# A change to a kernel

A Trainium2 kernel in raw Bass. Each change is traced through the code before it is run; then its result is given, and at the end why.

## The inputs

The reference program's inputs, by name, type and shape:

~~~text
L0_attn_x: float32 [16, 256, 128]
L0_attn_W1: float32 [128, 128]
L0_attn_b1: float32 [128]
L0_attn_W2: float32 [128, 128]
L0_attn_b2: float32 [128]
L0_attn_Wg: float32 [3072, 128]
L0_attn_bg: float32 [3072]
L0_attn_Wo: float32 [128, 1024]
L0_attn_bo: float32 [128]
L0_ffn_keys: float32 [16, 128]
L0_ffn_w1: float32 [16, 512, 128]
L0_ffn_b1: float32 [16, 512]
L0_ffn_w2: float32 [16, 128, 512]
L0_ffn_b2: float32 [16, 128]
L0_ffn_rw: float32 [16, 128]
L0_ffn_rb: float32 [16]
L1_attn_Wq: float32 [128, 128]
L1_attn_Wk: float32 [128, 128]
L1_attn_Wv: float32 [128, 128]
L1_attn_Wo: float32 [128, 128]
L1_attn_bo: float32 [128]
L1_attn_Aq: float32 [16, 128]
L1_attn_Bq: float32 [128, 16]
L1_attn_Ak: float32 [16, 128]
L1_attn_Bk: float32 [128, 16]
L1_attn_Av: float32 [16, 128]
L1_attn_Bv: float32 [128, 16]
L1_attn_Ao: float32 [16, 128]
L1_attn_Bo: float32 [128, 16]
L1_ffn_wf: float32 [128, 128]
L1_ffn_uf: float32 [128, 128]
L1_ffn_bf: float32 [128]
L1_ffn_wi: float32 [128, 128]
L1_ffn_ui: float32 [128, 128]
L1_ffn_bi: float32 [128]
L1_ffn_wc: float32 [128, 128]
L1_ffn_uc: float32 [128, 128]
L1_ffn_bc: float32 [128]
L1_ffn_wo: float32 [128, 128]
L1_ffn_uo: float32 [128, 128]
L1_ffn_bo: float32 [128]
L1_ffn_in_c: float32 [128]
~~~

## The kernel

This version passes the check below. Parts that the changes do not touch are left out, as marked.

~~~python
import concourse.bass as bass
from concourse import mybir
from contextlib import ExitStack
DT = mybir.dt
fp32, bf16, i32, u32 = DT.float32, DT.bfloat16, DT.int32, DT.uint32
ACT = mybir.ActivationFunctionType
ALU = mybir.AluOpType
B, N, D = 16, 256, 128
TOK = B * N
TT = N // 128
H, DH = 16, 64
PAIRS = H // 2
WINDOW = 64
SCALE0 = DH ** -0.5
E, TOPK, F = 16, 4, 512
FC = F // 128
H1, DH1 = 16, 8
SCALE1 = DH1 ** -0.5
RANK, LORA = 16, 1.0 / 16
NPART = 3
MROW = 64
NMAX = NPART * H // 2
BIG = 1.0e30
EPS = 1e-5
GT = 128
CAP = TOK + GT
DUMMY = E * CAP
NT = (TOK * TOPK + E * (GT - 1)) // GT
TURN = 8
NT += -NT % TURN
ROWS = DUMMY + GT
WA = F + FC
WB = FC * D + D
WCOLS = WA + WB
def batch_loop(eng, front, end, back, body):
    for b in range(front):
        body(b)
    with eng.Fori(front, end) as b:
        body(b)
    for b in range(end, end + back):
        body(b)
class Tally:
    FULL = 3
    def __init__(self, offsets):
        self.offsets = offsets
    def before(self, b, k=0):
        if not isinstance(b, int):
            n = len(self.offsets)
            return n * b + (self.before(self.FULL) - n * self.FULL + k)
        takes_place = [(c, n, any(0 <= c + o < B for o in offs)) for c in range(-3, b + 1) for n, offs in enumerate(self.offsets)]
        return sum(t for c, n, t in takes_place if (c, n) < (b, k))
def attention_loop(eng, body):
    for b in range(-3, 3):
        body(b, b % 3)
    with eng.Fori(0, 3) as i:
        for k in range(3):
            body(3 * i + (3 + k), k)
    for b in range(B - 4, B + 2):
        body(b, b % 3)
# ... lines 60 to 75 left out
def build(nc, t, out):
    ctx = ExitStack()
    with ctx:
        def sb(name, shape, dt=fp32, c=ctx):
            return c.enter_context(nc.sbuf_tensor(name, shape, dt))
        def sem(name):
            return ctx.enter_context(nc.semaphore(name))
        psum = ctx.enter_context(nc.psum_tensor("psum", [128, 8 * 512], fp32))
# ... lines 84 to 87 left out
        posf_all = sb("posf_all", [128, B * TT * TOPK])
        pos_all = sb("pos_all", [128, B * TT * TOPK], u32)
        gate_all = sb("gate_all", [128, B, TT * TOPK])
        count = sb("count", [128, E])
        first_row = sb("first_row", [128, E])
# ... lines 93 to 95 left out
        delta = sb("delta", [128, E])
        tile_no = sb("tile_no", [128, 2])
        past = sb("past", [128, E])
        skip = sb("skip", [128, E])
        ended = sb("ended", [128, 2, E])
        before_e = sb("before_e", [128, 2, E])
        tile_e = sb("tile_e", [128, 2])
        tile_s = sb("tile_s", [128, 2])
        used = sb("used", [128, 2])
        plan2 = sb("plan2", [128, 2, 2], i32)
        pad_at = sb("pad_at", [128, E], i32)
        plan = sb("plan", [1, 512], i32)
        zrow = sb("zrow", [128, D])
        minus_half = sb("minus_half", [128, 8])
# ... lines 110 to 121 left out
        V = sb("V", [128, TT, H * DH], c=a)
# ... lines 123 to 125 left out
        P = sb("P", [128, 2, TT, 2, N], c=a)
        rowsum = sb("rowsum", [128, 2, 4], c=a)
        rinv = sb("rinv", [128, 2, 4], c=a)
        PT = sb("PT", [128, 2, 2, 2 * N], c=a)
        OT = sb("OT", [128, 2, N], c=a)
# ... lines 131 to 166 left out
        cw = sb("cw", [128, 4, D])
        cwqk = sb("cwqk", [128, 2, D])
# ... lines 169 to 177 left out
        qst = [sb("qst0", [128, H, N], bf16), sb("qst1", [128, H, N], bf16),
               spare[:, 2 * B * N:2 * B * N + H * N // 2].bitcast(bf16).rearrange("q (h n) -> q h n", h=H)]
        kst = [sb("kst0", [128, H, N], bf16), sb("kst1", [128, H, N], bf16),
               spare[:, 2 * B * N + H * N // 2:2 * B * N + H * N].bitcast(bf16).rearrange("q (h n) -> q h n", h=H)]
        shift = qst[0][:, :, :].rearrange("q h n -> q (h n)").bitcast(fp32).rearrange("q (n e) -> q n e", e=E)
        v32 = sb("v32", [128, 3, TT, H, 32])
# ... lines 184 to 195 left out
        posc = sb("posc", [128, 2, TT * TOPK // 2], u32)
        gcur = sb("gcur", [128, 3, TT * TOPK])
# ... lines 198 to 201 left out
        parts = sb("parts", [128, NPART, 2 * N], bf16)
# ... lines 203 to 205 left out
        mrow = sb("mrow", [NMAX, 2, N], bf16)
# ... lines 207 to 223 left out
        UP = [psum[:, 0:1024], psum[:, 1024:2048]]
        TI, DN = [bank[4], bank[7]], [bank[5], bank[6]]
        S0, S1, PTA, PTB, OTB, J, Y, M = bank
        xs = nc.dram_tensor("xs", (ROWS, D), fp32, kind="Internal").ap()
        ys = nc.dram_tensor("ys", (NT * GT, D), fp32, kind="Internal").ap()
        qkd = nc.dram_tensor("qkd", (2, NPART, 128, N), bf16, kind="Internal").ap()
        zeros = nc.dram_tensor("zeros", (NMAX * H1, D), fp32, kind="Internal").ap()
        plan_d = nc.dram_tensor("plan_d", (128, 4), i32, kind="Internal").ap()
        names = """w_in xT_in0 xT_in1 xT_in2 xT_in3 wg_in rest_in x_in wall_in cst cst2 went_on hA_mm hA_act hB_mm h_ready
            qk_mm q_ev k_ev v_mm v_ev hv_ready
            scores shifted_ready exps rinv_ready pn_ready pn1_ready pt_mm ptA_ev ptB_ev pv_mm ot_ev wo_mm yT_ev
            m_y var_ready pow_ready x1c_ready m_x x1T_ready m_l mask_ready m_r pos_ready xsq_ready x1_kept scat exp_w top_ready
            ksq_ready rmat_ready a_done plan_ready zrow_ready plan_out plan_in pad_in
            b2_mm xg_in0 xg_in1 xg_in2 xg_in3 tin_mm xgT_ready wA_ready wB_ready up_mm hid_ready dn_mm yrow_ready ys_out
            cw_in lora_mm c_set cleared mrow_in to_full to_free st_full exps1 s_full max_done pv_full o_free full0 full1 free0 free1 a1_ready parts_ready
            qkd_out stk zeros_out nm_ready x2_ready x2_kept x3_ready x3_kept gate_act scan_done
# ... lines 240 to 245 left out
        def is_batch(b, off):
            return 0 <= b + off < B if isinstance(b, int) else True
        def need(eng, name, n):
            if not isinstance(n, int) or n > 0:
                eng.wait_ge(s[name], n)
        def need_alone(eng, name, n):
            if not isinstance(n, int) or n > 0:
                eng.wait_ge(s[name], n)
                eng.sem_inc(s["went_on"], 1)
        GROUPS = B // 4
        def has(b, off):
            return 0 <= b + off < B if isinstance(b, int) else True
        PRODUCTS = [(0, 0), (0, 1), (0, 2), (1, 0), (1, 1), (2, 0)]
        NSTK = len(PRODUCTS) + NPART + 1
        TMB, TOT, WO, GB, TX = (0, 0), (0, 1), (0, 2), (0, 3), (0, 4)
        QK, VP, GA, TMA = (1, 0), (1, 1), (1, 2), (1, 3)
        tally = [Tally([(0,), (-1,), (-1,), (-2,), (3, -1)]), Tally([(2,), (1,), (-2,), (1,)])]
        ST = psum[:, 0:1024]
        SB = [bank[2], bank[3], bank[4]]
        OB, TO, MIS = bank[5][:, 0:N], bank[5][:, N:2 * N], [bank[6], bank[7]]
        def shared(use):
            return MIS[use[0]]
        def need_full(eng, b, use):
            need(eng, f"full{use[0]}", tally[use[0]].before(b, use[1] + 1))
        def need_free(eng, b, use, done=0):
# ... lines 271 to 273 left out
        def quad(b, p):
            return (-1, 3) if p < 2 else (0, p // 2 - 1)
        def is_tile(i, p, off):
            return 0 <= TURN * i + p + off < NT if isinstance(i, int) else True
        def pad(eng, e):
            at = eng.value_load(pad_at[0:1, e:e + 1], min_val=0, max_val=DUMMY) if e < E else DUMMY
            eng.dma_start(xs[bass.ds(at, GT), :], zrow[:, :]).then_inc(s["pad_in"], 16)
        block = ctx.enter_context(nc.Block())
        NCH = TOK // 512
        @block.sync
        def _(sp):
            def load(dst, src, signal):
                dst = dst[:, :, :] if len(dst.shape) == 3 else dst[:, :]
                sp.dma_start(dst, t[src]).then_inc(s[signal], 16)
# ... lines 288 to 293 left out
                load(dst, src, "rest_in")
            sp.dma_start(x_all[:, :, :], t["x"].rearrange("(n p) d -> p n d", p=128)).then_inc(s["x_in"], 16)
            load(wall[:, :, 0:WA + FC * D + 1], "wall", "wall_in")
            sp.wait_ge(s["wo_mm"], PAIRS * B)
            for dst, src in ((cw, "cw"), (lora_a, "lora_a"), (lora_b, "lora_b"), (gw, "gw"), (gu, "gu"), (gcol, "gcol"), (bo1, "bo1"), (bo2, "bo2")):
                load(dst, src, "cw_in")
            sp.wait_ge(s["zrow_ready"], 1)
            for k in range(0, NMAX * H1, 128):
                sp.dma_start(zeros[k:k + 128, :], zrow[:, :]).then_inc(s["zeros_out"], 16)
            sp.wait_ge(s["plan_ready"], 1)
            sp.dma_start(plan_d, plan2[:, :, :].rearrange("q k c -> q (k c)")).then_inc(s["plan_out"], 16)
            sp.wait_ge(s["zrow_ready"], 1)
            for e in range(3):
                pad(sp, e)
            sp.wait_ge(s["plan_out"], 16)
            sp.dma_start(plan[:, :], plan_d.rearrange("(o t) c -> o (t c)", o=1)).then_inc(s["plan_in"], 16)
            for e in range(3, E // 2):
                pad(sp, e)
            sp.wait_ge(s["plan_in"], 16)
            sp.wait_ge(s["pad_in"], 16 * (E + 1))
            sp.wait_ge(s["a_done"], 4)
            def row_of(n):
                at = 2 * n + 1
# ... lines 317 to 331 left out
                        load_rows(n + 4, p % 4)
                    if p % 2 == 1 and is_tile(i, p, -5):
                        store_rows(n - 5, (p - 5) % 4)
            batch_loop(sp, 2, NT // TURN - 1, 2, body)
            sp.wait_ge(s["ys_out"], 8 * NT)
            def attention(b, par):
                if has(b, 0):
                    spread_maxima(b, TMB, par, 1)
                if has(b, 2):
                    load = (par + 2) % 3
                    need_alone(sp, "parts_ready", b + 3)
                    need_alone(sp, "stk", 16 * NSTK * (b + 2))
                    for w in range(2):
                        sp.dma_start(qkd[w].rearrange("a r n -> r a n"), parts[:, :, w * N:(w + 1) * N]).then_inc(s["qkd_out"], 16)
                    need_alone(sp, "qkd_out", 32 * (b + 3))
                    need_alone(sp, "st_full", 8 * b)
                    rows = qkd.rearrange("w a (d h) n -> w (a d) h n", h=H1)
                    n = 0
                    for qa in range(NPART):
                        count = NPART - qa
                        sp.dma_start(kst[load][DH1 * n:DH1 * (n + count), :, :], rows[1, 0:DH1 * count, :, :]).then_inc(s["stk"], 16)
                        for k in range(count):
                            sp.dma_start(qst[load][DH1 * (n + k):DH1 * (n + k + 1), :, :], rows[0, DH1 * qa:DH1 * (qa + 1), :, :]).then_inc(s["stk"], 16)
                        n += count
                    sp.dma_start(qst[load][MROW:MROW + NMAX, :, :], no_maxima).then_inc(s["stk"], 16)
                if has(b, 1):
                    spread_maxima(b, TMA, (par + 1) % 3, 0)
            def spread_maxima(b, use, slot, half):
                need_alone(sp, f"free{use[0]}", tally[use[0]].before(b, use[1] + 1))
                hh = H1 // 2
                sp.dma_start(qst[slot][MROW:MROW + NMAX, half * hh:half * hh + hh, :],
                             mrow[:, half, :].rearrange("q (o n) -> q o n", o=1).to_broadcast([NMAX, hh, N])).then_inc(s["mrow_in"], 16)
            no_maxima = zeros.bitcast(bf16).rearrange("(q h) n -> q h n", h=H1)
            sp.wait_ge(s["zeros_out"], 16 * NMAX * H1 // 128)
            sp.wait_ge(s["cleared"], 2)
            attention_loop(sp, attention)
# ... lines 368 to 379 left out
        def _(pool):
# ... lines 381 to 404 left out
            def body(b):
                for p in range(8):
# ... lines 407 to 415 left out
                    if p < 4 and is_batch(b, -2):
                        if p == 0:
                            need_alone(pool, "pos_ready", b - 1)
                        for k in (2 * p, 2 * p + 1):
                            nc.gpsimd.indirect_dma_start(
                                out=xs, out_offset=bass.IndirectOffsetOnAxis(pos[:, k:k + 1], 0),
                                in_=x1c[:, k // TOPK, :], in_offset=None).then_inc(s["scat"], 16)
# ... lines 423 to 434 left out
            def clear(k):
                g.drain()
                g.memset(qst[k][:, :, :].rearrange("q h n -> q (h n)").bitcast(fp32), 0.0)
                g.memset(kst[k][:, :, :].rearrange("q h n -> q (h n)").bitcast(fp32), 0.0)
            def select_rows():
                rows = kst[0][MROW:MROW + NMAX, :, :]
                g.drain()
                for half in range(2):
                    r = rows[:, half * H1 // 2:(half + 1) * H1 // 2, :]
                    for k in range(NPART):
                        g.affine_select(out=r, in_=r, compare_op=ALU.not_equal, fill=1.0, base=-k * H1 // 2,
                                        pattern=[[-1, H1 // 2], [0, N]], channel_multiplier=1)
                        g.drain()
            def select_copy(k):
                g.drain()
                g.tensor_copy(kst[k][MROW:MROW + NMAX, :, :].rearrange("q h n -> q (h n)").bitcast(fp32),
                              kst[0][MROW:MROW + NMAX, :, :].rearrange("q h n -> q (h n)").bitcast(fp32))
            npos = B * TT * TOPK
            pool.wait_ge(s["plan_ready"], 2)
            for e in range(E):
                g.tensor_scalar(shift[:, :, e], posf_all[:, :], first_row[:, e:e + 1], delta[:, e:e + 1], ALU.is_ge, ALU.mult)
            g.drain()
            at = posf_all[:, :].rearrange("q (n o) -> q n o", o=1)
            w = E // 2
            while w:
                g.tensor_tensor(shift[:, :, 0:w], shift[:, :, 0:w], shift[:, :, w:2 * w], ALU.add)
                g.drain()
                w //= 2
            g.tensor_tensor(at, at, shift[:, :, 0:1], ALU.add)
            g.drain()
            g.tensor_copy(pos_all[:, :], posf_all[:, :])
            g.drain()
            for k in range(2):
                clear(k)
            select_rows()
            select_copy(1)
            g.drain()
            g.memset(v32[:, :, :, :, :], 0.0)
            g.drain()
            g.memset(v32[:, :, :, :, DH1:DH1 + 1], 1.0).then_inc(s["cleared"], 1)
            pool.wait_ge(s["wB_ready"], NT)
            clear(2)
            select_copy(2)
            g.drain().then_inc(s["cleared"], 1)
            pool.wait_ge(s["ys_out"], 8 * NT)
            def fetch(b, par, half):
                if has(b, 5):
                    slot, count = (par + 2) % 3, TT * TOPK // 2
                    need_alone(pool, f"yk_in{half}", 16 * count * (b + 5))
                    if half == 0:
                        need_alone(pool, "comb_done", b + 3)
                        g.tensor_copy(gcur[:, slot, :], gate_all[:, bass.ds(b + 5, 1), :].rearrange("q o k -> q (o k)")).then_inc(s["gates_in"], 1)
                    first = bass.ds((b + 5) * TT * TOPK + count * half, count)
                    g.tensor_copy(posc[:, half, :], pos_all[:, first]).then_inc(s["posc_ready"], 1)
                    need_alone(pool, "posc_ready", 2 * (b + 5) + (half + 1))
                    for n in range(count):
                        g.indirect_dma_start(out=yk[:, slot, count * half + n, :], out_offset=None, in_=ys,
                                             in_offset=bass.IndirectOffsetOnAxis(posc[:, half, n:n + 1], 0)).then_inc(s[f"yk_in{half}"], 16)
            def deviations(b):
                if has(b, 3) or has(b, -1):
                    n = TT * (has(b, 3) + has(b, -1))
                    need_alone(pool, "var2_ready", b + 4)
                    g.tensor_tensor(rstd2[:, 0, 0:n], ve2[:, 0, 0:n], minus_half[:, 0:n], ALU.pow).then_inc(s["pow2_ready"], 1)
            def keep(b):
                if has(b, -1):
                    need(pool, "x3_ready", b)
                    g.tensor_copy(x_all[:, bass.ds((b - 1) * TT, TT), :], x3c[:, :, :]).then_inc(s["x3_kept"], 1)
                if has(b, 3):
                    need_alone(pool, "x2_ready", b + 4)
                    g.tensor_tensor(x_all[:, bass.ds((b + 3) * TT, TT), :], x2c[:, :, :],
                                    bo1[:, :].rearrange("q (o d) -> q o d", o=1).to_broadcast([128, TT, D]), ALU.add).then_inc(s["x2_kept"], 1)
            def combine(b, par):
                if has(b, 4):
                    need_alone(pool, "weighed", 2 * (b + 5))
                    y4 = yk[:, (par + 1) % 3, :, :].rearrange("q (i k) d -> q i k d", i=TT)
                    g.tensor_tensor(y4[:, :, 0:2, :], y4[:, :, 0:2, :], y4[:, :, 2:4, :], ALU.add)
                    g.drain()
                    g.tensor_tensor(acc, y4[:, :, 0, :], y4[:, :, 1, :], ALU.add)
                    g.drain()
                    g.tensor_tensor(acc, acc, x_all[:, bass.ds((b + 4) * TT, TT), :], ALU.add).then_inc(s["comb_done"], 1)
# ... lines 515 to 533 left out
                new_state(b)
                fetch(b, par, 1)
            pool.sem_inc(s["x3_kept"], 1)
            for b in range(-5, 2):
                outputs(b, b % 3)
            with pool.Fori(0, 3) as i:
                for k in range(3):
# ... lines 541 to 547 left out
        def _(pe):
# ... lines 549 to 698 left out
            def tiles(i):
                for p in range(TURN):
                    n, two = TURN * i + p, p % 2
                    if is_tile(i, p, 0):
                        need(pe, "xgT_ready", n + 1)
                        need(pe, "wA_ready", n + 1)
                        need(pe, "hid_ready", 4 * n - 4)
                        for f in range(FC):
                            at = (f // 2) * 512 + (f % 2) * GT
                            mm(UP[two][:, at:at + GT], wA[:, p % 4, f * 128:(f + 1) * 128], xgT[:, p % 4, :], start=True, stop=True).then_inc(s["up_mm"], 1)
                    if is_tile(i, p, 2):
                        rows_in(n + 2, (p + 2) % 4, 16 * (i * (TURN // 4) + (p + 2) // 4) + 16)
                    if is_tile(i, p, -2):
                        m = (p - 2) % 4
                        need(pe, "hid_ready", 4 * n - 4)
                        need(pe, "wB_ready", n - 1)
                        need(pe, "yrow_ready", n - 3)
                        for f in range(FC):
                            last = mm(DN[two][:, 0:D], hid[:, m, f, :], wB[:, m, f * D:(f + 1) * D], start=(f == 0), stop=(f == FC - 1))
                        last.then_inc(s["dn_mm"], 1)
            batch_loop(pe, 2, NT // TURN - 1, 2, tiles)
            pe.wait_ge(s["c_set"], 1)
            pe.wait_ge(s["cleared"], 2)
            def attention(b, par):
                nxt = (par + 1) % 3
                for p in range(8):
# ... lines 725 to 785 left out
                        for it in range(TT):
                            last = mm(shared(WO)[:, it * D:(it + 1) * D], oT[:, it * 128:(it + 1) * 128], cw[:, 3, :], start=True, stop=True)
                        last.then_inc(s[f"full{WO[0]}"], 1)
                    if p == 7 and (has(b, 3) or has(b, -1)):
                        need_free(pe, b, TX)
                        if has(b, 3):
                            need(pe, "x2_ready", b + 4)
# ... lines 793 to 796 left out
                            for it in range(TT):
                                last = nc.tensor.transpose(shared(TX)[:, N + it * 128:N + (it + 1) * 128], x3c[:, it, :], ident[:, :])
                        last.then_inc(s[f"full{TX[0]}"], 1)
                    scores(b, p, nxt)
            def scores(b, p, nxt):
                if not has(b, 1):
                    return
                if p == 0:
                    need(pe, "stk", 16 * NSTK * (b + 2))
                for h in (2 * p, 2 * p + 1):
                    need(pe, "max_done", H1 * (b + 1) + (h - 2))
                    for it in range(TT):
                        last = mm(SB[(nxt + h) % 3][:, it * N:(it + 1) * N], qst[nxt][:, h, it * 128:(it + 1) * 128],
                                  kst[nxt][:, h, :], start=True, stop=True)
                    last.then_inc(s["s_full"], 1)
# ... lines 812 to 869 left out
        def _(act):
# ... lines 871 to 931 left out
                act.wait_ge(s["b2_mm"], k + 4)
                sc.copy(wall[:, k:k + 4, WA + FC * D:WCOLS], psum[:, k * D:(k + 4) * D].rearrange("q (e d) -> q e d", e=4))
            act.drain().then_inc(s["a_done"], 1)
            act.wait_ge(s["plan_ready"], 1)
            act.wait_ge(s["zrow_ready"], 1)
            for e in range(E // 2, E + 1):
                pad(act, e)
            act.wait_ge(s["a_done"], 4)
            def tiles(i):
                for p in range(TURN):
                    n, two = TURN * i + p, p % 2
                    if is_tile(i, p, 0):
                        need(act, "dn_mm", n - 3)
                        for f in range(FC):
                            at = (f // 2) * 512 + (f % 2) * GT
                            need(act, "up_mm", 4 * n + (2 * (f // 2) + 2))
                            sc.activation(hid[:, p % 4, f, :], UP[two][:, at:at + GT], ACT.Gelu, bias=wA[:, p % 4, F + f:F + f + 1]).then_inc(s["hid_ready"], 1)
            batch_loop(act, 2, NT // TURN - 1, 2, tiles)
            def attention(b, par):
                for p in range(8):
                    off, j = quad(b, p)
                    if has(b, 0):
                        need(act, "st_full", 8 * b + p + 1)
                        need(act, "pv_full", 4 * b + (p // 2 - 1))
                        sc.activation(pc[:, p % 4, :, :, :].rearrange("q h j n -> q (h j n)"), ST, ACT.Exp, scale=SCALE1).then_inc(s["exps1"], 1)
                    if p % 2 == 0 and has(b, off):
                        need(act, "pv_full", 4 * b + p // 2)
                        need(act, "to_full", 4 * b + (p // 2 - 1))
                        sc.activation(oTc[:, :], OB, ACT.Copy).then_inc(s["o_free"], 1)
                    if p == 2 and has(b, -1):
                        need_full(act, b, TOT)
                        sc.activation(oT[:, :], shared(TOT)[:, 0:N], ACT.Copy).then_inc(s[f"free{TOT[0]}"], 1)
                    if p == 3 and has(b, 1):
                        need_full(act, b, VP)
                        for jt in range(TT):
                            last = sc.activation(v32[:, (par + 1) % 3, jt, :, 0:DH1], shared(VP)[:, jt * D:(jt + 1) * D].rearrange("q (h d) -> q h d", h=H1), ACT.Copy)
                        last.then_inc(s[f"free{VP[0]}"], 1)
                    if p == 1 and has(b, 0):
                        maxima_row(b, TMB, 1)
                    if p == 1 and has(b, 2):
                        need_full(act, b, QK)
                        need(act, "qkd_out", 32 * (b + 2))
                        sc.activation(parts[:, 0, :], shared(QK)[:, :], ACT.Copy).then_inc(s["a1_ready"], 1)
                    if p == 4 and has(b, -2):
                        need_full(act, b, GA)
                        sc.activation(tf[:, :], shared(GA)[:, 0:N], ACT.Tanh, bias=gcol[:, 0:1], scale=0.5)
                        sc.activation(ti[:, :], shared(GA)[:, N:2 * N], ACT.Tanh, bias=gcol[:, 1:2], scale=0.5).then_inc(s[f"free{GA[0]}"], 1)
                    if p == 6 and has(b, -2):
                        need_full(act, b, GB)
                        sc.activation(tg[:, :], shared(GB)[:, 0:N], ACT.Tanh, bias=gcol[:, 2:3]).then_inc(s["gate_act"], 1)
                        sc.activation(xo_all[:, bass.ds((b - 2) * TT, TT), :].rearrange("q i d -> q (i d)"), shared(GB)[:, N:2 * N], ACT.Copy).then_inc(s[f"free{GB[0]}"], 1)
                    if p == 5 and has(b, 1):
                        maxima_row(b, TMA, 0)
                    if p in (5, 6) and has(b, 3) and has(b, 4):
                        if not (isinstance(b, int) and b == -3):
                            weigh(b, par, p - 5)
                    if p == 7 and (has(b, 3) or has(b, -1)):
                        need_full(act, b, TX)
                        if has(b, 3):
                            last = sc.activation(x2T[:, par, :], shared(TX)[:, 0:N], ACT.Copy)
                        if has(b, -1):
                            last = sc.activation(x3T[:, :], shared(TX)[:, N:2 * N], ACT.Copy)
                        last.then_inc(s[f"free{TX[0]}"], 1)
                    if p == 7 and isinstance(b, int) and b == -3:
                        for half in range(2):
                            weigh(b, par, half)
            def weigh(b, par, half):
                slot, count = (par + 1) % 3, TT * TOPK // 2
                need(act, f"yk_in{half}", 16 * count * (b + 5))
                need(act, "gates_in", b + 5)
                for n in range(count * half, count * half + count):
                    last = sc.activation(yk[:, slot, n, :], yk[:, slot, n, :], ACT.Identity, scale=gcur[:, slot, n:n + 1])
                last.then_inc(s["weighed"], 1)
            def maxima_row(b, use, half):
                need_full(act, b, use)
                sc.activation(mrow[:, half, :], shared(use).bitcast(bf16)[0:NMAX, 0:N], ACT.Copy).then_inc(s[f"free{use[0]}"], 1)
            for half in range(2):
                weigh(-4, -4 % 3, half)
            attention_loop(act, attention)
            for c in range(GROUPS):
# ... lines 1012 to 1020 left out
        def _(dve):
# ... lines 1022 to 1027 left out
            v.tensor_scalar(first_row[:, :], first_row[:, :], 16.0, None, ALU.mult).then_inc(s["rmat_ready"], 1)
            dve.wait_ge(s["ksq_ready"], 1)
            v.tensor_tensor(rconst[:, :], rconst[:, :], M[:, 0:E], ALU.subtract).then_inc(s["rmat_ready"], 1)
# ... lines 1031 to 1162 left out
            v.tensor_tensor(tile_s[:, :], tile_s[:, :], used[:, :], ALU.mult)
            v.drain()
            v.tensor_scalar(plan2[:, :, 1], tile_s[:, :], float(DUMMY), None, ALU.add)
            v.tensor_tensor(skip[:, :], count[:, :], first_row[:, :], ALU.add)
            v.drain()
            v.tensor_copy(pad_at[:, :], skip[:, :])
            v.drain().then_inc(s["plan_ready"], 1)
            v.tensor_tensor(past[:, :], ncum[:, :], ntile[:, :], ALU.subtract)
            v.drain()
# ... lines 1172 to 1174 left out
            v.tensor_tensor(delta[:, 1:E], past[:, 1:E], past[:, 0:E - 1], ALU.subtract).then_inc(s["plan_ready"], 1)
            dve.wait_ge(s["lora_mm"], 1)
            for k in range(2):
                v.scalar_tensor_tensor(cwqk[:, k, :].rearrange("q (d h) -> q h d", h=H1), MIS[1][:, k * D:(k + 1) * D].rearrange("q (h d) -> q h d", h=H1), LORA,
                                       cw[:, k, :].rearrange("q (h d) -> q h d", h=H1), ALU.mult, ALU.add)
            v.scalar_tensor_tensor(cw[:, 2:4, :], MIS[1][:, 2 * D:4 * D].rearrange("q (k d) -> q k d", k=2), LORA, cw[:, 2:4, :], ALU.mult, ALU.add)
            v.drain().then_inc(s["c_set"], 1)
            dve.wait_ge(s["wall_in"], 16)
# ... lines 1183 to 1193 left out
            def weights_A(e, par):
                v.tensor_copy(wA[:, par, :], wall[:, bass.ds(e, 1), 0:WA].rearrange("q o c -> q (o c)")).then_inc(s["wA_ready"], 1)
# ... lines 1196 to 1205 left out
            def tiles(i):
                for p in range(TURN):
                    n, q = TURN * i + p, (p + 2) % 4
                    if is_tile(i, p, 2):
                        e = expert_of(n + 2)
                        need(dve, "hid_ready", 4 * n - 4)
                        weights_A(e, q)
                        need(dve, "up_mm", 4 * n - 4)
                        rows_T(n + 2, q)
                    if is_tile(i, p, -2):
                        m = (p - 2) % 4
                        need(dve, "dn_mm", n - 1)
                        need(dve, "ys_out", 16 * ((n - 4) // 2) if isinstance(n, int) else 8 * TURN * i + (16 * ((p - 4) // 2)))
                        v.tensor_tensor(yrow[:, m, :], DN[p % 2][:, 0:D], wB[:, m, FC * D:FC * D + D], ALU.add).then_inc(s["yrow_ready"], 1)
                    if is_tile(i, p, 2):
                        need(dve, "yrow_ready", n - 1)
                        weights_B(e, q)
            batch_loop(dve, 2, NT // TURN - 1, 2, tiles)
            def row_maxima(b, p, par):
                if not has(b, 1):
                    return
# ... lines 1227 to 1339 left out
    for dst, src in (("w1T", "attn_W1"), ("w2T", "attn_W2"), ("wgT", "attn_Wg"), ("keysT", "ffn_keys"), ("rwT", "ffn_rw")):
# ... lines 1341 to 1363 left out
def kernel(**inputs):
# ... lines 1365 to 1369 left out
    t = {k[3:]: nc.dram_tensor(k, v.shape, my.dt.float32, kind="ExternalInput").ap() for k, v in arrays.items()}
    out = nc.dram_tensor("out", (TOK, D), my.dt.float32, kind="ExternalOutput").ap()
# ... lines 1372 to 1375 left out
~~~

## The check

Each version is built for the chip and then run in the instruction-level simulator with its race detector on. The run must end, and the outputs must be finite and agree with the reference within bounds. A version can fail by a data race, a semaphore race, a deadlock, NaN or inf, wrong values, a read of memory that it has not written, or a refusal by the build. The simulator fills memory that was never written with NaN and refuses most reads of bytes that still belong to an earlier tile.

## Change 1, to the kernel above

~~~diff
--- before.py
+++ after.py
@@ -1,3 +1,4 @@
+import itertools
 import concourse.bass as bass
 from concourse import mybir
 from contextlib import ExitStack
@@ -96,14 +97,12 @@
         delta = sb("delta", [128, E])
         tile_no = sb("tile_no", [128, 2])
         past = sb("past", [128, E])
-        skip = sb("skip", [128, E])
         ended = sb("ended", [128, 2, E])
         before_e = sb("before_e", [128, 2, E])
         tile_e = sb("tile_e", [128, 2])
         tile_s = sb("tile_s", [128, 2])
         used = sb("used", [128, 2])
         plan2 = sb("plan2", [128, 2, 2], i32)
-        pad_at = sb("pad_at", [128, E], i32)
         plan = sb("plan", [1, 512], i32)
         zrow = sb("zrow", [128, D])
         minus_half = sb("minus_half", [128, 8])
@@ -226,14 +225,14 @@
         S0, S1, PTA, PTB, OTB, J, Y, M = bank
         xs = nc.dram_tensor("xs", (ROWS, D), fp32, kind="Internal").ap()
         ys = nc.dram_tensor("ys", (NT * GT, D), fp32, kind="Internal").ap()
-        qkd = nc.dram_tensor("qkd", (2, NPART, 128, N), bf16, kind="Internal").ap()
+        qkd = nc.dram_tensor("qkd", (2, 2, NPART, 64, N), bf16, kind="Internal").ap()
         zeros = nc.dram_tensor("zeros", (NMAX * H1, D), fp32, kind="Internal").ap()
         plan_d = nc.dram_tensor("plan_d", (128, 4), i32, kind="Internal").ap()
         names = """w_in xT_in0 xT_in1 xT_in2 xT_in3 wg_in rest_in x_in wall_in cst cst2 went_on hA_mm hA_act hB_mm h_ready
             qk_mm q_ev k_ev v_mm v_ev hv_ready
             scores shifted_ready exps rinv_ready pn_ready pn1_ready pt_mm ptA_ev ptB_ev pv_mm ot_ev wo_mm yT_ev
             m_y var_ready pow_ready x1c_ready m_x x1T_ready m_l mask_ready m_r pos_ready xsq_ready x1_kept scat exp_w top_ready
-            ksq_ready rmat_ready a_done plan_ready zrow_ready plan_out plan_in pad_in
+            ksq_ready rmat_ready a_done plan_ready zrow_ready plan_out plan_in filled
             b2_mm xg_in0 xg_in1 xg_in2 xg_in3 tin_mm xgT_ready wA_ready wB_ready up_mm hid_ready dn_mm yrow_ready ys_out
             cw_in lora_mm c_set cleared mrow_in to_full to_free st_full exps1 s_full max_done pv_full o_free full0 full1 free0 free1 a1_ready parts_ready
             qkd_out stk zeros_out nm_ready x2_ready x2_kept x3_ready x3_kept gate_act scan_done
@@ -275,9 +274,6 @@
             return (-1, 3) if p < 2 else (0, p // 2 - 1)
         def is_tile(i, p, off):
             return 0 <= TURN * i + p + off < NT if isinstance(i, int) else True
-        def pad(eng, e):
-            at = eng.value_load(pad_at[0:1, e:e + 1], min_val=0, max_val=DUMMY) if e < E else DUMMY
-            eng.dma_start(xs[bass.ds(at, GT), :], zrow[:, :]).then_inc(s["pad_in"], 16)
         block = ctx.enter_context(nc.Block())
         NCH = TOK // 512
         @block.sync
@@ -294,6 +290,16 @@
                 load(dst, src, "rest_in")
             sp.dma_start(x_all[:, :, :], t["x"].rearrange("(n p) d -> p n d", p=128)).then_inc(s["x_in"], 16)
             load(wall[:, :, 0:WA + FC * D + 1], "wall", "wall_in")
+            sp.wait_ge(s["zrow_ready"], 1)
+            rows = xs[0:DUMMY, :].rearrange("(e r) d -> r e d", e=E)
+            nothing = zrow[:, :].rearrange("q (o d) -> q o d", o=1).to_broadcast([128, E, D])
+            for c in range(CAP // 128):
+                if c % 2 == 0 and c > 0:
+                    sp.wait_ge(s["filled"], 16 * c)
+                if c >= 4:
+                    sp.wait_ge(s["wo_mm"], PAIRS * (c // 2 - 1))
+                sp.dma_start(rows[128 * c:128 * c + 128, :, :], nothing).then_inc(s["filled"], 16)
+            sp.dma_start(xs[DUMMY:ROWS, :], zrow[:, :]).then_inc(s["filled"], 16)
             sp.wait_ge(s["wo_mm"], PAIRS * B)
             for dst, src in ((cw, "cw"), (lora_a, "lora_a"), (lora_b, "lora_b"), (gw, "gw"), (gu, "gu"), (gcol, "gcol"), (bo1, "bo1"), (bo2, "bo2")):
                 load(dst, src, "cw_in")
@@ -302,15 +308,10 @@
                 sp.dma_start(zeros[k:k + 128, :], zrow[:, :]).then_inc(s["zeros_out"], 16)
             sp.wait_ge(s["plan_ready"], 1)
             sp.dma_start(plan_d, plan2[:, :, :].rearrange("q k c -> q (k c)")).then_inc(s["plan_out"], 16)
-            sp.wait_ge(s["zrow_ready"], 1)
-            for e in range(3):
-                pad(sp, e)
             sp.wait_ge(s["plan_out"], 16)
             sp.dma_start(plan[:, :], plan_d.rearrange("(o t) c -> o (t c)", o=1)).then_inc(s["plan_in"], 16)
-            for e in range(3, E // 2):
-                pad(sp, e)
             sp.wait_ge(s["plan_in"], 16)
-            sp.wait_ge(s["pad_in"], 16 * (E + 1))
+            sp.wait_ge(s["filled"], 16 * (CAP // 128 + 1))
             sp.wait_ge(s["a_done"], 4)
             def row_of(n):
                 at = 2 * n + 1
@@ -332,36 +333,30 @@
                         load_rows(n + 4, p % 4)
                     if p % 2 == 1 and is_tile(i, p, -5):
                         store_rows(n - 5, (p - 5) % 4)
-            batch_loop(sp, 2, NT // TURN - 1, 2, body)
+            for i in range(NT // TURN):
+                body(i)
             sp.wait_ge(s["ys_out"], 8 * NT)
             def attention(b, par):
-                if has(b, 0):
-                    spread_maxima(b, TMB, par, 1)
                 if has(b, 2):
                     load = (par + 2) % 3
                     need_alone(sp, "parts_ready", b + 3)
                     need_alone(sp, "stk", 16 * NSTK * (b + 2))
                     for w in range(2):
-                        sp.dma_start(qkd[w].rearrange("a r n -> r a n"), parts[:, :, w * N:(w + 1) * N]).then_inc(s["qkd_out"], 16)
-                    need_alone(sp, "qkd_out", 32 * (b + 3))
+                        for e in range(2):
+                            sp.dma_start(qkd[w, e].rearrange("a r n -> r a n"), parts[64 * e:64 * e + 64, :, w * N:(w + 1) * N]).then_inc(s["qkd_out"], 16)
+                    need_alone(sp, "qkd_out", 64 * (b + 3))
                     need_alone(sp, "st_full", 8 * b)
-                    rows = qkd.rearrange("w a (d h) n -> w (a d) h n", h=H1)
+                    rows = [qkd[w].rearrange("e a (d h) n -> (a d) e (h n)", h=H1 // 2) for w in range(2)]
+                    q, k = [x[load].rearrange("q (e h) n -> q e (h n)", e=2) for x in (qst, kst)]
                     n = 0
                     for qa in range(NPART):
                         count = NPART - qa
-                        sp.dma_start(kst[load][DH1 * n:DH1 * (n + count), :, :], rows[1, 0:DH1 * count, :, :]).then_inc(s["stk"], 16)
-                        for k in range(count):
-                            sp.dma_start(qst[load][DH1 * (n + k):DH1 * (n + k + 1), :, :], rows[0, DH1 * qa:DH1 * (qa + 1), :, :]).then_inc(s["stk"], 16)
+                        sp.dma_start(k[DH1 * n:DH1 * (n + count), :, :], rows[1][0:DH1 * count, :, :]).then_inc(s["stk"], 16)
+                        for m in range(count):
+                            sp.dma_start(q[DH1 * (n + m):DH1 * (n + m + 1), :, :], rows[0][DH1 * qa:DH1 * (qa + 1), :, :]).then_inc(s["stk"], 16)
                         n += count
-                    sp.dma_start(qst[load][MROW:MROW + NMAX, :, :], no_maxima).then_inc(s["stk"], 16)
-                if has(b, 1):
-                    spread_maxima(b, TMA, (par + 1) % 3, 0)
-            def spread_maxima(b, use, slot, half):
-                need_alone(sp, f"free{use[0]}", tally[use[0]].before(b, use[1] + 1))
-                hh = H1 // 2
-                sp.dma_start(qst[slot][MROW:MROW + NMAX, half * hh:half * hh + hh, :],
-                             mrow[:, half, :].rearrange("q (o n) -> q o n", o=1).to_broadcast([NMAX, hh, N])).then_inc(s["mrow_in"], 16)
-            no_maxima = zeros.bitcast(bf16).rearrange("(q h) n -> q h n", h=H1)
+                    sp.dma_start(q[MROW:MROW + NMAX, :, :], no_maxima).then_inc(s["stk"], 16)
+            no_maxima = zeros.bitcast(bf16).rearrange("(e q h) n -> q e (h n)", e=2, h=H1 // 2)
             sp.wait_ge(s["zeros_out"], 16 * NMAX * H1 // 128)
             sp.wait_ge(s["cleared"], 2)
             attention_loop(sp, attention)
@@ -416,6 +411,7 @@
                     if p < 4 and is_batch(b, -2):
                         if p == 0:
                             need_alone(pool, "pos_ready", b - 1)
+                            need_alone(pool, "filled", 32 * (b - 1))
                         for k in (2 * p, 2 * p + 1):
                             nc.gpsimd.indirect_dma_start(
                                 out=xs, out_offset=bass.IndirectOffsetOnAxis(pos[:, k:k + 1], 0),
@@ -436,58 +432,78 @@
                 g.drain()
                 g.memset(qst[k][:, :, :].rearrange("q h n -> q (h n)").bitcast(fp32), 0.0)
                 g.memset(kst[k][:, :, :].rearrange("q h n -> q (h n)").bitcast(fp32), 0.0)
-            def select_rows():
-                rows = kst[0][MROW:MROW + NMAX, :, :]
-                g.drain()
-                for half in range(2):
-                    r = rows[:, half * H1 // 2:(half + 1) * H1 // 2, :]
-                    for k in range(NPART):
-                        g.affine_select(out=r, in_=r, compare_op=ALU.not_equal, fill=1.0, base=-k * H1 // 2,
-                                        pattern=[[-1, H1 // 2], [0, N]], channel_multiplier=1)
-                        g.drain()
             def select_copy(k):
                 g.drain()
                 g.tensor_copy(kst[k][MROW:MROW + NMAX, :, :].rearrange("q h n -> q (h n)").bitcast(fp32),
                               kst[0][MROW:MROW + NMAX, :, :].rearrange("q h n -> q (h n)").bitcast(fp32))
             npos = B * TT * TOPK
             pool.wait_ge(s["plan_ready"], 2)
+            tile = itertools.count(1)
+            def next_tile():
+                pool.wait_ge(s["wA_ready"], next(tile))
             for e in range(E):
-                g.tensor_scalar(shift[:, :, e], posf_all[:, :], first_row[:, e:e + 1], delta[:, e:e + 1], ALU.is_ge, ALU.mult)
-            g.drain()
+                for half in (slice(0, npos // 2), slice(npos // 2, npos)):
+                    next_tile()
+                    g.tensor_scalar(shift[:, half, e], posf_all[:, half], first_row[:, e:e + 1], delta[:, e:e + 1], ALU.is_ge, ALU.mult)
             at = posf_all[:, :].rearrange("q (n o) -> q n o", o=1)
             w = E // 2
             while w:
-                g.tensor_tensor(shift[:, :, 0:w], shift[:, :, 0:w], shift[:, :, w:2 * w], ALU.add)
                 g.drain()
+                step = min(npos, 256 // w)
+                for n in range(0, npos, step):
+                    next_tile()
+                    g.tensor_tensor(shift[:, n:n + step, 0:w], shift[:, n:n + step, 0:w], shift[:, n:n + step, w:2 * w], ALU.add)
                 w //= 2
+            g.drain()
+            next_tile()
             g.tensor_tensor(at, at, shift[:, :, 0:1], ALU.add)
             g.drain()
             g.tensor_copy(pos_all[:, :], posf_all[:, :])
             g.drain()
             for k in range(2):
-                clear(k)
-            select_rows()
-            select_copy(1)
+                for x in (qst[k], kst[k]):
+                    for h in range(0, H1, 4):
+                        next_tile()
+                        g.memset(x[:, h:h + 4, :].rearrange("q h n -> q (h n)").bitcast(fp32), 0.0)
+            rows = [kst[k][MROW:MROW + NMAX, :, :] for k in range(2)]
+            for h in range(0, H1 // 2, 2):
+                r = rows[0][:, h:h + 2, :]
+                for k in range(NPART):
+                    g.drain()
+                    next_tile()
+                    g.affine_select(out=r, in_=r, compare_op=ALU.not_equal, fill=1.0, base=-k * H1 // 2 - h,
+                                    pattern=[[-1, 2], [0, N]], channel_multiplier=1)
+            for dst in (rows[0][:, H1 // 2:H1, :], rows[1][:, 0:H1 // 2, :], rows[1][:, H1 // 2:H1, :]):
+                for h in range(0, H1 // 2, 4):
+                    g.drain()
+                    next_tile()
+                    g.tensor_copy(dst[:, h:h + 4, :].rearrange("q h n -> q (h n)").bitcast(fp32),
+                                  rows[0][:, h:h + 4, :].rearrange("q h n -> q (h n)").bitcast(fp32))
             g.drain()
-            g.memset(v32[:, :, :, :, :], 0.0)
+            for k in range(3):
+                for it in range(TT):
+                    next_tile()
+                    g.memset(v32[:, k, it, :, :], 0.0)
             g.drain()
+            next_tile()
             g.memset(v32[:, :, :, :, DH1:DH1 + 1], 1.0).then_inc(s["cleared"], 1)
             pool.wait_ge(s["wB_ready"], NT)
             clear(2)
             select_copy(2)
             g.drain().then_inc(s["cleared"], 1)
             pool.wait_ge(s["ys_out"], 8 * NT)
-            def fetch(b, par, half):
+            def fetch(b, par, half, begin=0, end=TT * TOPK // 2):
                 if has(b, 5):
                     slot, count = (par + 2) % 3, TT * TOPK // 2
-                    need_alone(pool, f"yk_in{half}", 16 * count * (b + 5))
-                    if half == 0:
-                        need_alone(pool, "comb_done", b + 3)
-                        g.tensor_copy(gcur[:, slot, :], gate_all[:, bass.ds(b + 5, 1), :].rearrange("q o k -> q (o k)")).then_inc(s["gates_in"], 1)
-                    first = bass.ds((b + 5) * TT * TOPK + count * half, count)
-                    g.tensor_copy(posc[:, half, :], pos_all[:, first]).then_inc(s["posc_ready"], 1)
-                    need_alone(pool, "posc_ready", 2 * (b + 5) + (half + 1))
-                    for n in range(count):
+                    if begin == 0:
+                        need_alone(pool, f"yk_in{half}", 16 * count * (b + 5))
+                        if half == 0:
+                            need_alone(pool, "comb_done", b + 3)
+                            g.tensor_copy(gcur[:, slot, :], gate_all[:, bass.ds(b + 5, 1), :].rearrange("q o k -> q (o k)")).then_inc(s["gates_in"], 1)
+                        first = bass.ds((b + 5) * TT * TOPK + count * half, count)
+                        g.tensor_copy(posc[:, half, :], pos_all[:, first]).then_inc(s["posc_ready"], 1)
+                        need_alone(pool, "posc_ready", 2 * (b + 5) + (half + 1))
+                    for n in range(begin, end):
                         g.indirect_dma_start(out=yk[:, slot, count * half + n, :], out_offset=None, in_=ys,
                                              in_offset=bass.IndirectOffsetOnAxis(posc[:, half, n:n + 1], 0)).then_inc(s[f"yk_in{half}"], 16)
             def deviations(b):
@@ -534,7 +550,25 @@
                 new_state(b)
                 fetch(b, par, 1)
             pool.sem_inc(s["x3_kept"], 1)
-            for b in range(-5, 2):
+            fetch(-5, -5 % 3, 0)
+            fetch(-5, -5 % 3, 1)
+            fetch(-4, -4 % 3, 0, 0, 2)
+            combine(-4, -4 % 3)
+            fetch(-4, -4 % 3, 0, 2, 3)
+            deviations(-3)
+            fetch(-4, -4 % 3, 0, 3, 4)
+            fetch(-4, -4 % 3, 1)
+            keep(-3)
+            fetch(-3, -3 % 3, 0)
+            combine(-3, -3 % 3)
+            fetch(-3, -3 % 3, 1, 0, 1)
+            deviations(-2)
+            fetch(-3, -3 % 3, 1, 1, 4)
+            keep(-2)
+            fetch(-2, -2 % 3, 0)
+            combine(-2, -2 % 3)
+            fetch(-2, -2 % 3, 1)
+            for b in range(-1, 2):
                 outputs(b, b % 3)
             with pool.Fori(0, 3) as i:
                 for k in range(3):
@@ -716,7 +750,8 @@
                         for f in range(FC):
                             last = mm(DN[two][:, 0:D], hid[:, m, f, :], wB[:, m, f * D:(f + 1) * D], start=(f == 0), stop=(f == FC - 1))
                         last.then_inc(s["dn_mm"], 1)
-            batch_loop(pe, 2, NT // TURN - 1, 2, tiles)
+            for i in range(NT // TURN):
+                tiles(i)
             pe.wait_ge(s["c_set"], 1)
             pe.wait_ge(s["cleared"], 2)
             def attention(b, par):
@@ -786,6 +821,7 @@
                         for it in range(TT):
                             last = mm(shared(WO)[:, it * D:(it + 1) * D], oT[:, it * 128:(it + 1) * 128], cw[:, 3, :], start=True, stop=True)
                         last.then_inc(s[f"full{WO[0]}"], 1)
+                    scores(b, p, nxt)
                     if p == 7 and (has(b, 3) or has(b, -1)):
                         need_free(pe, b, TX)
                         if has(b, 3):
@@ -797,7 +833,6 @@
                             for it in range(TT):
                                 last = nc.tensor.transpose(shared(TX)[:, N + it * 128:N + (it + 1) * 128], x3c[:, it, :], ident[:, :])
                         last.then_inc(s[f"full{TX[0]}"], 1)
-                    scores(b, p, nxt)
             def scores(b, p, nxt):
                 if not has(b, 1):
                     return
@@ -932,10 +967,6 @@
                 act.wait_ge(s["b2_mm"], k + 4)
                 sc.copy(wall[:, k:k + 4, WA + FC * D:WCOLS], psum[:, k * D:(k + 4) * D].rearrange("q (e d) -> q e d", e=4))
             act.drain().then_inc(s["a_done"], 1)
-            act.wait_ge(s["plan_ready"], 1)
-            act.wait_ge(s["zrow_ready"], 1)
-            for e in range(E // 2, E + 1):
-                pad(act, e)
             act.wait_ge(s["a_done"], 4)
             def tiles(i):
                 for p in range(TURN):
@@ -946,7 +977,8 @@
                             at = (f // 2) * 512 + (f % 2) * GT
                             need(act, "up_mm", 4 * n + (2 * (f // 2) + 2))
                             sc.activation(hid[:, p % 4, f, :], UP[two][:, at:at + GT], ACT.Gelu, bias=wA[:, p % 4, F + f:F + f + 1]).then_inc(s["hid_ready"], 1)
-            batch_loop(act, 2, NT // TURN - 1, 2, tiles)
+            for i in range(NT // TURN):
+                tiles(i)
             def attention(b, par):
                 for p in range(8):
                     off, j = quad(b, p)
@@ -967,11 +999,14 @@
                             last = sc.activation(v32[:, (par + 1) % 3, jt, :, 0:DH1], shared(VP)[:, jt * D:(jt + 1) * D].rearrange("q (h d) -> q h d", h=H1), ACT.Copy)
                         last.then_inc(s[f"free{VP[0]}"], 1)
                     if p == 1 and has(b, 0):
-                        maxima_row(b, TMB, 1)
+                        maxima_row(b, TMB, par, 1)
                     if p == 1 and has(b, 2):
                         need_full(act, b, QK)
-                        need(act, "qkd_out", 32 * (b + 2))
+                        need(act, "qkd_out", 64 * (b + 2))
                         sc.activation(parts[:, 0, :], shared(QK)[:, :], ACT.Copy).then_inc(s["a1_ready"], 1)
+                    if p == 1 and isinstance(b, int) and b in (-2, -1):
+                        for half in range(2):
+                            weigh(b - 1, (b - 1) % 3, half)
                     if p == 4 and has(b, -2):
                         need_full(act, b, GA)
                         sc.activation(tf[:, :], shared(GA)[:, 0:N], ACT.Tanh, bias=gcol[:, 0:1], scale=0.5)
@@ -981,9 +1016,9 @@
                         sc.activation(tg[:, :], shared(GB)[:, 0:N], ACT.Tanh, bias=gcol[:, 2:3]).then_inc(s["gate_act"], 1)
                         sc.activation(xo_all[:, bass.ds((b - 2) * TT, TT), :].rearrange("q i d -> q (i d)"), shared(GB)[:, N:2 * N], ACT.Copy).then_inc(s[f"free{GB[0]}"], 1)
                     if p == 5 and has(b, 1):
-                        maxima_row(b, TMA, 0)
+                        maxima_row(b, TMA, (par + 1) % 3, 0)
                     if p in (5, 6) and has(b, 3) and has(b, 4):
-                        if not (isinstance(b, int) and b == -3):
+                        if not (isinstance(b, int) and b < -1):
                             weigh(b, par, p - 5)
                     if p == 7 and (has(b, 3) or has(b, -1)):
                         need_full(act, b, TX)
@@ -992,9 +1027,6 @@
                         if has(b, -1):
                             last = sc.activation(x3T[:, :], shared(TX)[:, N:2 * N], ACT.Copy)
                         last.then_inc(s[f"free{TX[0]}"], 1)
-                    if p == 7 and isinstance(b, int) and b == -3:
-                        for half in range(2):
-                            weigh(b, par, half)
             def weigh(b, par, half):
                 slot, count = (par + 1) % 3, TT * TOPK // 2
                 need(act, f"yk_in{half}", 16 * count * (b + 5))
@@ -1002,9 +1034,13 @@
                 for n in range(count * half, count * half + count):
                     last = sc.activation(yk[:, slot, n, :], yk[:, slot, n, :], ACT.Identity, scale=gcur[:, slot, n:n + 1])
                 last.then_inc(s["weighed"], 1)
-            def maxima_row(b, use, half):
+            def maxima_row(b, use, slot, half):
                 need_full(act, b, use)
                 sc.activation(mrow[:, half, :], shared(use).bitcast(bf16)[0:NMAX, 0:N], ACT.Copy).then_inc(s[f"free{use[0]}"], 1)
+                need_alone(act, f"free{use[0]}", tally[use[0]].before(b, use[1] + 1))
+                hh = H1 // 2
+                act.dma_start(qst[slot][MROW:MROW + NMAX, half * hh:half * hh + hh, :],
+                              mrow[:, half, :].rearrange("q (o n) -> q o n", o=1).to_broadcast([NMAX, hh, N])).then_inc(s["mrow_in"], 16)
             for half in range(2):
                 weigh(-4, -4 % 3, half)
             attention_loop(act, attention)
@@ -1163,9 +1199,6 @@
             v.tensor_tensor(tile_s[:, :], tile_s[:, :], used[:, :], ALU.mult)
             v.drain()
             v.tensor_scalar(plan2[:, :, 1], tile_s[:, :], float(DUMMY), None, ALU.add)
-            v.tensor_tensor(skip[:, :], count[:, :], first_row[:, :], ALU.add)
-            v.drain()
-            v.tensor_copy(pad_at[:, :], skip[:, :])
             v.drain().then_inc(s["plan_ready"], 1)
             v.tensor_tensor(past[:, :], ncum[:, :], ntile[:, :], ALU.subtract)
             v.drain()
@@ -1175,8 +1208,10 @@
             v.tensor_tensor(delta[:, 1:E], past[:, 1:E], past[:, 0:E - 1], ALU.subtract).then_inc(s["plan_ready"], 1)
             dve.wait_ge(s["lora_mm"], 1)
             for k in range(2):
-                v.scalar_tensor_tensor(cwqk[:, k, :].rearrange("q (d h) -> q h d", h=H1), MIS[1][:, k * D:(k + 1) * D].rearrange("q (h d) -> q h d", h=H1), LORA,
-                                       cw[:, k, :].rearrange("q (h d) -> q h d", h=H1), ALU.mult, ALU.add)
+                for e in range(2):
+                    half = slice(k * D + 64 * e, k * D + 64 * e + 64)
+                    v.scalar_tensor_tensor(cwqk[:, k, 64 * e:64 * e + 64].rearrange("q (d h) -> q h d", h=H1 // 2), MIS[1][:, half].rearrange("q (h d) -> q h d", h=H1 // 2), LORA,
+                                           cw[:, k, 64 * e:64 * e + 64].rearrange("q (h d) -> q h d", h=H1 // 2), ALU.mult, ALU.add)
             v.scalar_tensor_tensor(cw[:, 2:4, :], MIS[1][:, 2 * D:4 * D].rearrange("q (k d) -> q k d", k=2), LORA, cw[:, 2:4, :], ALU.mult, ALU.add)
             v.drain().then_inc(s["c_set"], 1)
             dve.wait_ge(s["wall_in"], 16)
@@ -1220,7 +1255,8 @@
                     if is_tile(i, p, 2):
                         need(dve, "yrow_ready", n - 1)
                         weights_B(e, q)
-            batch_loop(dve, 2, NT // TURN - 1, 2, tiles)
+            for i in range(NT // TURN):
+                tiles(i)
             def row_maxima(b, p, par):
                 if not has(b, 1):
                     return
~~~

### Trace

1. Hunks in order.
 - `itertools` is imported. `skip`, `pad_at`, `pad` and the semaphore `pad_in` go; `filled` comes.
 - `qkd` becomes (2, 2, 3, 64, 256).
 - Sync: 33 + 1 zero DMAs into `xs`, throttled by `filled` and `wo_mm`; the pads go.
 - Sync: `batch_loop(sp, 2, NT // TURN - 1, 2, body)` becomes `for i in range(NT // TURN)`. The same is done on pe, act and dve.
 - Sync attention: `spread_maxima` goes to the act queue inside `maxima_row`; the `qkd` stores become four per batch; `stk` loads use merged (h n).
 - Pool: a `filled` wait before the scatter; the set-up of `shift`, `qst`, `kst`, `v32` is cut into pieces behind `next_tile`; the prologue of `outputs` is written out for b = -5..-2.
 - pe: `scores` moves ahead of the TX block.
 - act: pads go, `weigh` for batches 1 and 2 moves, `qkd_out` is counted by 64.
 - dve: `pad_at` goes, `cwqk` is laid out per half of the heads.

2. Is the fill complete and ordered with the scatter? CAP = 4096 + 128 = 4224, so CAP//128 = 33 chunks and one DMA for the dummy rows: 34 × 16 = 544, equal to `16 * (CAP // 128 + 1)`. Before an even c, `sp.wait_ge(s["filled"], 16 * c)` needs every issued DMA, so the counts 32, 64, ... cannot be met by later ones. Pool at b = 2 waits 32: chunks 0 and 1, 256 rows per expert, as many as one batch can fill. At b = 17 it waits 512: 32 chunks. Full increments mean landed data, as the Trainium skill states in its page on DMA.

3. Can the throttle lock up? c = 4 waits `wo_mm` 8, c = 32 waits 120 of 128. Pool at b needs chunk 2b-3, hence `wo_mm` 8(b-3), batches 0 to b-4. Nothing printed makes those wait on pool's later body. The producer of `zrow_ready` is left out, so it carries no weight here.

4. The `qkd` layout. `qkd[w, e]` is (3, 64, 256), rearranged to (64, 3, 256), against `parts[64e:64e+64, :, ...]`: equal shapes. Reading, a has stride 64·256 and d has 8 steps of 8·256, so (a d) merges; (h n) is 2048 long. Row 64e + 8d + h holds head 8e + h, and `cwqk` writes "(d h)" from "(h d)" within the same 64 columns, so both sides agree. `stk` gets 3 + 6 + 1 = 10 DMAs, NSTK = 6 + 3 + 1 = 10. `qkd_out` gets 64 per batch and sync and act both wait in 64s. Whether `qk_evac` also waits on it is left out.

5. The pool pieces. Counted calls of `next_tile`: 32 for the shifts; w = 8, 4, 2, 1 give steps 32, 64, 128, 128, so 4 + 2 + 1 + 1 = 8; one for `at`; 16 memsets; 4 × 3 = 12 selects; 3 × 2 = 6 copies; 6 for `v32`; one last. Total 82. `wA_ready` reaches NT. NT = (16384 + 2032)//128 = 143, then + 1 = 144, so 82 is reached. The select: base -8k - h with channel q and -hh is zero where q - 8k = h + hh, the earlier rule; the drains stand between dependent pieces.

6. Does moving the maxima DMA to act lose an order? It follows `need_alone(act, f"free{use[0]}", ...)`, which covers the activation that writes `mrow`. The zero rows loaded under `stk` come earlier through `need(pe, "stk", ...)` in `scores`, then the maxima, the transpose and `need_full`. Its `mrow_in` readers on pe are left out; per-batch counts are unchanged.

7. The unrolled tile loops. The old call is front 2, end = NT//TURN - 1 = 17, back 2. `for b in range(end, end + back)` gives b = 17 and 18. So the old trips are 0, 1, 2..16, 17, 18: nineteen. The new `range(NT // TURN)` is range(18): trips 0..17. What did trip 18 do?
 - `is_tile(18, p, 0)`: 144 + p < 144 is false for all p.
 - `is_tile(18, p, -2)`: 142 + p < 144 holds for p = 0, 1. That is the down matmul on pe and `yrow` on dve for tiles 142 and 143.
 - sync, `if p % 2 == 1 and is_tile(i, p, -5)`: 139 + p < 144 holds for p = 1 and 3, the stores `store_rows(140, ...)` and `store_rows(142, ...)`.

8. Does anything after the loops make these up? First trip, i = 0: the off -2 work begins at p = 2 with tile 0. Middle trip, i = 8: n = 64..71 handles tiles 62..69. Last new trip, i = 17: n = 136..143 handles tiles 134..141. On pe the lines after the loop are `pe.wait_ge(s["c_set"], 1)` and `pe.wait_ge(s["cleared"], 2)`; on sync, `sp.wait_ge(s["ys_out"], 8 * NT)`; on dve the attention functions. No drain trip is printed there. `dn_mm` and `yrow_ready` end at 142.

9. Follow it to the wait. `ys_out` is awaited at 8 × 144 = 1152 = 72 stores × 16, a store covering two tiles (p odd only). At i = 17, p = 7 the last store is `store_rows(138, ...)`. Stores begin with tiles 0, 2, ..., 138: 70 of them, 70 × 16 = 1120. The body of `store_rows` is left out, but the old total has to be 1152 for the passing version to go on, and two of its calls are gone. So `sp.wait_ge(s["ys_out"], 8 * NT)` is never met. Pool stands at `pool.wait_ge(s["ys_out"], 8 * NT)`, so no `fetch` runs, `yk_in0` stays at 0, and act waits in `weigh(-4, ...)`. pe and dve stop behind them.

10. The remaining places. Pool's prologue keeps the order of `posc_ready`: batch 0 halves 0 and 1, batch 1 half 0 then 1, and so on. `weigh` keeps batch order 0, 1, 2, 3 (b = -2 and -1 at p = 1, then p = 5 and 6). `scores` before TX needs `max_done` only up to 13 heads of that batch, from `s_full` of earlier p. One build question stays: `x[load].rearrange` is called on `qst[0]` without an index first, where other lines index first; nothing printed says that it is refused.

11. Weighing. The lost trip 18 holds on every schedule: 1120 of 1152 on `ys_out`, with sync and pool waiting for ever. A race or a build refusal is only possible and has no line to show it. The forecast is a hang after the expert tiles.

Verdict before the run: it deadlocks (chance of passing: 3 in 100).

### Result

The version deadlocked.

~~~text
DeadlockException: Deadlock detected!
simulate(): machine quiescent with 19 timeline(s) still parked — deadlock:
  The program has branches, so an instruction said to be still to come may never run.
  Core 0: SP is stuck at I-2815 (EventSemaphore, just before kernel.py:346): ys_out (Sem171) is 1120 and must be >= 1152. Everything found on this core that adds to it has run; SP I-2811 (DMACopy, kernel.py:326) is the last in program order.
  Core 0: PL is stuck at I-3786 (EventSemaphore, just before kernel.py:502): ys_out (Sem171) is 1120 and must be >= 1152. Everything found on this core that adds to it has run; SP I-2811 (DMACopy, kernel.py:326) is the last in program order.
  Core 0: DVE is stuck at I-19098 (BNStats, kernel.py:63): comb_done (Sem205) is 0 and must be >= 1. PL I-3836 (TensorTensor, kernel.py:530) would add 1, but comes 35 instructions after I-3786, where PL is stuck; 9 m
~~~

## Trying a fix

Steps 7 to 9 found it. SP and PL are stuck on `ys_out`, 1120 against 1152; DVE's missing `comb_done` comes from PL, and the message is cut after it. All four `range(NT // TURN)` loops lose trip 18; each needs it back, unrolled.

~~~diff
--- before.py
+++ after.py
@@ -334,5 +334,5 @@
                     if p % 2 == 1 and is_tile(i, p, -5):
                         store_rows(n - 5, (p - 5) % 4)
-            for i in range(NT // TURN):
+            for i in range(NT // TURN + 1):
                 body(i)
             sp.wait_ge(s["ys_out"], 8 * NT)
@@ -751,5 +751,5 @@
                             last = mm(DN[two][:, 0:D], hid[:, m, f, :], wB[:, m, f * D:(f + 1) * D], start=(f == 0), stop=(f == FC - 1))
                         last.then_inc(s["dn_mm"], 1)
-            for i in range(NT // TURN):
+            for i in range(NT // TURN + 1):
                 tiles(i)
             pe.wait_ge(s["c_set"], 1)
@@ -978,5 +978,5 @@
                             need(act, "up_mm", 4 * n + (2 * (f // 2) + 2))
                             sc.activation(hid[:, p % 4, f, :], UP[two][:, at:at + GT], ACT.Gelu, bias=wA[:, p % 4, F + f:F + f + 1]).then_inc(s["hid_ready"], 1)
-            for i in range(NT // TURN):
+            for i in range(NT // TURN + 1):
                 tiles(i)
             def attention(b, par):
@@ -1256,5 +1256,5 @@
                         need(dve, "yrow_ready", n - 1)
                         weights_B(e, q)
-            for i in range(NT // TURN):
+            for i in range(NT // TURN + 1):
                 tiles(i)
             def row_maxima(b, p, par):
~~~

Trip 18 yields tiles 142 and 143 and the stores from 140 and 142, so `ys_out` reaches 72 × 16 = 1152; `is_tile` drops all work past tile 143. The build already passed. The risk is what the hang hid: pool's written-out prologue, the moved `weigh` calls, the maxima DMA on act and the split `qkd` layout have not run. Their printed counts agree, but several readers are left out. Chance of passing: 82 in 100.

The patched version passed the check.

The run confirms the cause: with trip 18 back, both waits on `ys_out` are met and the other changes pass in the simulator; the patched version was not run on a chip. The patch cures the fault and keeps the unrolled loops. "Each needs it back" is false for act: its `tiles` holds only `is_tile(i, p, 0)`, which is false for all of trip 18, so that edit adds an empty trip.

## Why change 1 failed

The rule comes from the code: a pipelined loop needs enough trips, or work after it, to drain its longest lag, here the offset -5 of the stores, so tile 143 falls in trip (143 + 5) // 8 = 18. Before the change, the back part of `batch_loop` protected these lines, because it ran trips 17 and 18 after the `Fori`, whose last trip is 16.

A chip would hang too: everything found that adds to `ys_out` has run, and no later instruction adds to it.

The trace in hindsight. The forecast was right. Step 7 decided it by counting nineteen old trips against eighteen, and step 9 reached the count that the message repeats. Step 9 rested on the left-out body of `store_rows` for 16 per store of two tiles; the message agrees with it. The patched version differs from the failing one in the four loop bounds alone, so the other changes, among them the fill of `xs`, the `next_tile` pieces, the maxima on the act queue and the un-indexed `x[load].rearrange`, passed the check in the simulator.

To carry over. When a front, loop and back construct is replaced by a plain range, count the old trips including those past the end, and check that each lagging stage still reaches its last tile and the final semaphore total.
